# A change to a kernel

A Trainium2 kernel in raw Bass. Each change is traced through the code before it is run; then its result is given, and at the end why.

## The inputs

From the reference program:

~~~python
kernel_name = 'mk_xattn_ffn_d1_seqx_r2_2f3fee'
~~~

The reference program's inputs, by name, type and shape:

~~~text
x: float32 [8, 1024, 512]
ctx_1024: float32 [8, 1024, 512]
L0_xattn_igate_w: float32 [8, 1536]
L0_xattn_igate_b: float32 [8]
L0_xattn_fgate_w: float32 [8, 1536]
L0_xattn_fgate_b: float32 [8]
L0_xattn_norm_w: float32 [512]
L0_ffn_w_gate: float32 [1408, 512]
L0_ffn_w_up: float32 [1408, 512]
L0_ffn_w_down: float32 [512, 1408]
~~~

## The kernel

This version passes the check below. Parts that the changes do not touch are left out, as marked.

~~~python
from contextlib import ExitStack
import numpy as np
import concourse.bass as bass
from concourse import mybir
ALU = mybir.AluOpType
ACT = mybir.ActivationFunctionType
AX = mybir.AxisListType
F32 = mybir.dt.float32
F16 = mybir.dt.float16
BF16 = mybir.dt.bfloat16
I32 = mybir.dt.int32
P = 128
# ... lines 13 to 22 left out
class Tile:
# ... lines 24 to 37 left out
    def done(self, back=0, k=1):
        return k * (self.first - back + 1)
    def of(self, k, i):
        return k * self.first + i + 1
    def dma(self, ring, back=0):
        return 16 * ((self.first - back) // ring + 1)
# ... lines 44 to 49 left out
def mlstm_fp4_ffn(nc, x, ctx_in, ig_w, ig_b, fg_w, fg_b, norm_w, w_gate, w_up, w_down, out):
    B, S, E = x.shape
    NH = ig_w.shape[0]
    DH = E // NH
    I = w_gate.shape[0]
    NT = B * S // P
    EC = E // P
    IC = I // P
    HC = NH // 2
    DA = DH + 1
    S2 = P // 2
# ... lines 61 to 66 left out
    max_dram = nc.dram_tensor("max_dram", [NT // 4, GR * S2], F32, kind="Internal").ap()
    xh_dram = nc.dram_tensor("xh_dram", [2, P, E], F32, kind="Internal").ap()
    warp_dram = nc.dram_tensor("warp_dram", [NT // 4, 3 * QR * S2], F32, kind="Internal").ap()
    def tokens(dram, t):
        return dram[2 * t.p:2 * t.p + 2, t.chunk * S2:(t.chunk + 1) * S2, :]
    with ExitStack() as stack:
# ... lines 73 to 96 left out
        f_abs = sb("f_abs", [GR, S2]); f_exp = sb("f_exp", [GR, S2]); f_log = sb("f_log", [GR, S2]); f_neg = sb("f_neg", [GR, S2])
        ig = sb("ig", [GR, S2])
        F = sb("F", [GR, S2])
        mw = sb("mw", [GR, 2, S2])
        mc = sb("mc", [GR, 2])
        rows = sb("rows", [P, 2, S2])
        cols = sb("cols", [P, 2, 4, QR])
        cn = sb("cn", [P, E])
        mb_D = sb("mb_D", [P, 2, NH, S2])
        mb = mb_D[:, 0]
        D = mb_D[:, 1].rearrange("p (r c) s -> p r c s", r=2)
        wb = sb("wb", [P, 2, HC, S2])
        xw = sb("xw", [P, 2, HC, S2])
        vc = [sb(f"vc{i}", [P, NH, DA]) for i in range(2)]
        vk = sb("vk", [P, NH, DA])
        St = [sb(f"St{i}", [P, 2, HC, DA]) for i in range(4)]
        uc = sb("uc", [P, NH, DA]); sq = sb("sq", [P, NH, DH]); un = sb("un", [P, NH, DH])
# ... lines 114 to 147 left out
        g_v = wb[0:32, :, :, :].rearrange("p b c s -> p (b c s)")
# ... lines 149 to 152 left out
        def xin(t):
            return xb[:, :] if t.first >= 4 else x1[t.first][:, :] if t.first < 2 else (sq, un)[t.first - 2][:, :, :].rearrange("p h d -> p (h d)")
# ... lines 155 to 170 left out
        def per_block(ap):
            return ap.unsqueeze(2).broadcast_to([ap.shape[0], ap.shape[1], BLOCK])
        def per_head(ap, n):
            return ap.unsqueeze(2).broadcast_to([ap.shape[0], ap.shape[1], n])
        def col(kind, t):
            b = NH * (t.slot % 4)
            return cols[:, t.slot // 4, kind, b:b + NH]
        def pair(t, n):
            b = 2 * ((t.parity * NP + n) % 2)
            return bank[b], bank[b + 1]
        def gates(t):
            bank = R2 if t.first < 8 else DOWN
            return bank[:, 0:2 * P], bank[:, 2 * P:2 * P + S2], bank[0:GR, 2 * P + S2:3 * P]
        RT = R2[:, 3 * P:4 * P]
        WROW = bank[3][:, 0:P]
        U = [b[:, 0:HC * DA].rearrange("p (c d) -> p c d", d=DA) for b in (R2, R0)]
        HALF = [slice(0, P // 2), slice(P // 2, P)]
        def state_sum(t, b):
            if b == 0:
                bk = R1[:, 0:HC * DA]
            elif t.first < 2:
                bk = bank[3][:, P:P + HC * DA]
            elif t.first < 4:
                bk = R0[:, 0:HC * DA]
            else:
                bk = pair(t.back(2), 1)[0][:, 0:HC * DA]
            return bk.rearrange("p (c d) -> p c d", d=DA)
        S_ = {n: sem("s_" + n) for n in (
            "fill", "const", "g_in", "g_sum", "gT_ps", "gT", "pick", "zero",
            "w_am", "w_wm", "w_row", "w_top", "w_all", "w_pw", "w_ws", "w_wi", "w_xn", "w_zb", "w_z", "w_t", "w_q", "w_qs", "w_tr", "w_hi", "w_lo",
            "x_in", "c_in", "cn_in", "mb_in", "wb_in", "max_out", "warp_out",
# ... lines 202 to 208 stand in the diff
            "ht", "hinv", "hp", "osc", "hs2",
            "h_lo0", "h_lo1", "h_lo2", "hqT0", "hqT1", "hqT2", "down0", "down1", "down2", "out")}
        s_wl = [[sem(f"s_wl{i}{b}") for b in range(WL[i])] for i in range(2)]
        s_wtr = [sem(f"s_wtr{i}") for i in range(4)]
        s_x1_in = [sem(f"s_x1_in{i}") for i in range(4)]
        s_xqT = [sem(f"s_xqT{i}") for i in range(2)]
        s_stored = [sem(f"s_stored{i}") for i in range(2)]
        s_gu, s_silu, s_h = ([S_[f"{k}{n}"] for n in range(NP)] for k in ("gu", "silu", "h"))
        s_C, s_uc = ([sem(f"s_{k}{n}") for n in range(2)] for k in ("C", "uc"))
        s_hx, s_hz, s_h_t, s_h_q, s_h_qs, s_h_hi = ([sem(f"s_{k}{n}") for n in range(NP)] for k in ("hx", "hz", "h_t", "h_q", "h_qs", "h_hi"))
        s_h_lo, s_hqT, s_down = ([S_[f"{k}{n}"] for n in range(NP)] for k in ("h_lo", "hqT", "down"))
        W_SRC = [lambda b: w_gate[b * P:(b + 1) * P, :], lambda b: w_up[b * P:(b + 1) * P, :],
                 lambda b: w_down[:, b * P:(b + 1) * P].rearrange("(j p) n -> p j n", p=P)]
        T = [Tile(n) for n in range(NT)]
        FIRST = 10
        PICKED = 6 + 16
        LAST = NT + 11
        END = NT + 7
        def turns(e, turn, last=LAST):
            for u in range(FIRST, last):
                turn(e, u)
        def final(t):
            return t.first == NT - 1
        def down_bank(t):
            return R0 if final(t) else DOWN
        block = stack.enter_context(nc.Block())
        def sp_stored(e, t):
# ... lines 236 to 284 left out
                    e.dma_start(cf[:, :].rearrange("p (k b q f) -> p b q k f", k=EC, b=2, f=SQ)[:, b, q], rows[b, q]).then_inc(S_["cz_in"], 16)
        def sp_mb_in(e, t):
            if t.at_start(0):
                e.wait_ge(S_["gT_ps"], 1)
            if t.has(1):
                e.wait_ge(S_["D"], t.done(1))
            e.wait_ge(S_["max_out"], t.dma(4))
            row = max_dram[t.chunk, :].rearrange("(k n r) -> k n r", k=2, n=4)[:, t.p, :]
            e.dma_start(mb[:, :, :].rearrange("p h s -> p (h s)"), row.unsqueeze(1).broadcast_to([2, S2, NH * S2])).then_inc(S_["mb_in"], 16)
        def sp_xqT(e, t):
            if t.at_start(0):
                e.wait_ge(S_["w_lo"], 2 * NG)
            if t.at_start(1):
                e.wait_ge(S_["w_ws"], 3)
                e.wait_ge(S_["w_wi"], 6 * len(PARTS))
            e.wait_ge(S_["x_lo"], t.done())
            if t.has(2):
                e.wait_ge(s_gu[2], t.done(2))
            e.dma_start_transpose(xqT[t.parity][:, :, :], xqs[:, :, :].rearrange("p s d -> p (s d)")).then_inc(s_xqT[t.parity], 16)
        def sp_rows_out(e, t):
            if t.slot % 4 == 3:
                e.wait_ge(S_["gate"], t.quads_of(3, 2))
                e.dma_start(max_dram[t.chunk, :].rearrange("(r s) -> r s", s=S2), mw[:, 0, :]).then_inc(S_["max_out"], 16)
                e.wait_ge(S_["warp"], t.quads())
                again = warp_dram[t.chunk, :].rearrange("(r s) -> r s", s=S2)
                e.dma_start(again[0:GR, :], mw[:, 1, :]).then_inc(S_["warp_out"], 16)
                e.dma_start(again[GR:GR + QR, :], mw[0:QR, 1, :]).then_inc(S_["warp_out"], 16)
        def sp_wb_in(e, t):
# ... lines 313 to 319 stand in the diff
                row = warp_dram[t.chunk, :].rearrange("(k n r i) -> k n r i", k=3, n=4, r=2)[par:par + 2, t.p, par, :]
                e.dma_start(wb[par * DH:(par + 1) * DH, :, :, :].rearrange("p b c s -> p (b c s)"),
                            row.unsqueeze(0).broadcast_to([DH, 2, HC * S2])).then_inc(S_["wb_in"], 16)
        def sp_cn_in(e, t):
            if t.has(1):
                e.wait_ge(S_["vc"], t.done(1))
                e.wait_ge(S_["st_mm"], t.done(1))
            to = cn[:, :].rearrange("p (c r d) -> p r c d", r=2, d=DH)
            rows = tokens(ctx_in, t).rearrange("b s (c r d) -> r b s c d", r=2, d=DH)
            e.dma_start(to[:, 0], rows[0]).then_inc(S_["cn_in"], 16)
            for b in range(2):
                e.dma_start(to[HALF[1 - b], 1], rows[1, b]).then_inc(S_["cn_in"], 16)
        def sp_w_in(e, m, b):
            if m == 2:
                e.wait_ge(S_["w_lo"], b + 1)
            dst = group(m, b) if m < 2 else group(m, b).rearrange("p (j n) -> p j n", j=EC)
            e.dma_start(dst, W_SRC[m](b)).then_inc(s_wl[m % 2][b * WL[m % 2] // NG], 16)
        def sp_w_T(e, b):
            e.wait_ge(S_["w_lo"], 2 * NG + b + 1)
            for half in range(2):
                e.dma_start_transpose(wdT[half][:, b, :].rearrange("p (j q) -> p j q", j=EC), wsp[b % 4][:, half, :]).then_inc(s_wtr[b % 4], 16)
        def sp_g_in(e):
            e.wait_ge(S_["fill"], 5)
            for k, (w, bias) in enumerate(((ig_w, ig_b), (fg_w, fg_b))):
                for par in range(2):
                    at = slice(NH * k + HC * par, NH * k + HC * (par + 1))
                    half = w.rearrange("(c r) e -> r c e", r=2)[par]
# ... lines 347 to 350 left out
            e.dma_start(nw[:, :, :].rearrange("p h d -> p (h d)"), norm_w.rearrange("(a e) -> a e", a=1).broadcast_to([P, E])).then_inc(S_["g_in"], 16)
# ... lines 352 to 422 left out
        def pe_gu(e, t, n):
# ... lines 424 to 428 left out
            if n == 0:
                e.wait_ge(s_xqT[t.parity], t.dma(2))
                if t.has(3) and t.back(-1).live(NT):
                    e.wait_ge(S_["St"], t.done(-1))
            if t.at_start(0) and n == 1:
                e.wait_ge(S_["St"], T[1].done())
# ... lines 435 to 438 left out
            for c in range(EC):
# ... lines 440 to 442 left out
                first, last = c == 0, c == EC - 1
                for k, (o, x, w) in enumerate(((g, hi, wgT[0]), (y, hi, wuT[0]), (g, hi, wgT[1]), (y, hi, wuT[1]), (g, lo, wgT[0]), (y, lo, wuT[0]))):
                    i = e.matmul(o[:, 0:width], x, w[:, c, n0:n0 + width], start=first and k < 2, stop=last and k >= 4)
            i.then_inc(s_gu[n], 1)
        def pe_qk(e, t):
# ... lines 448 to 452 left out
            if t.has(1):
                e.wait_ge(s_uc[0], t.done(1))
                e.wait_ge(s_uc[1], t.done(1))
                e.wait_ge(S_["St"], t.done(1))
            for c in range(HC):
                for b in range(2):
                    for par in range(2):
                        r = slice(par * DH, (par + 1) * DH)
                        i = e.matmul((R0, R1)[par][HALF[par ^ b], c * S2:(c + 1) * S2], cT[r, t.slot, c, HALF[b]], xT[r, t.slot, c, HALF[b]],
                                     start=True, stop=True)
            i.then_inc(S_["qk"], 1)
# ... lines 464 to 474 left out
        def pe_c_T(e, t):
            if t.at_start(0):
                e.wait_ge(S_["const"], 2)
            e.wait_ge(S_["c_in"], t.dma(1))
# ... lines 479 to 515 left out
        def pe_u(e, t):
# ... lines 517 to 526 left out
            if t.has(4):
                e.wait_ge(S_["St"], t.done(4))
            e.wait_ge(S_["xw"], t.done())
            e.wait_ge(s_C[0], t.done())
            def old(c, b):
                for par in range(2):
                    r = HALF[par]
                    i = e.matmul(U[par][HALF[b], c, :], xw[r, b, c, :], St[t.p][r, b, c, :], start=(c == 0), stop=False)
                return i
            def new(c, b):
                for k in range(2):
                    r, par = HALF[k], k ^ b
                    i = e.matmul(U[par][HALF[b], c, :], D[r, par, c, :], vc[t.parity][r, 2 * c + par, :], start=False, stop=(c == HC - 1))
                return i
            old(0, 1)
            for c in range(1, HC):
                i = old(c, 1)
                old(c - 1, 0)
            i.then_inc(S_["u_old"], 1)
            e.wait_ge(S_["vc"], t.done())
            e.wait_ge(s_C[1], t.done())
            old(HC - 1, 0)
            new(0, 0)
            new(1, 0)
            e.wait_ge(S_["u_old"], t.done())
            new(0, 1)
            for c in range(2, HC):
                new(c, 0)
                new(c - 1, 1)
            new(HC - 1, 1).then_inc(S_["u"], 1)
        def pe_st_mm(e, t):
# ... lines 558 to 560 left out
            e.wait_ge(S_["cn_in"], t.of(48, 47))
            e.wait_ge(S_["vk"], t.done())
# ... lines 563 to 566 left out
            for c in range(HC):
                for par in range(2):
                    for b in range(2):
                        h, r = 2 * c + par, HALF[par ^ b]
                        i = e.matmul(state_sum(t, b)[HALF[par], c, :], cn[r, h * DH:(h + 1) * DH], vk[r, h, :], start=True, stop=True)
            i.then_inc(S_["st_mm"], 1)
        def pe_down(e, t, n):
# ... lines 574 to 577 left out
            e.wait_ge(s_hqT[n], t.dma(1))
# ... lines 579 to 654 left out
        def act_D(e, t):
            e.wait_ge(S_["mb_in"], t.dma(1))
# ... lines 657 to 660 left out
            for par in range(2):
                for c in range(HC):
                    h = par * HC + c
                    i = e.activation(D[:, par, c, :], mb[:, h, :], ACT.Exp, bias=bias[:, h:h + 1], scale=-1.0)
            i.then_inc(S_["D"], 1)
        def act_cols(e, t):
            if t.slot % 4 == 3:
                half = t.slot // 4
                e.wait_ge(S_["row_T"], t.quads())
                if t.has(8):
                    e.wait_ge(S_["vk"], t.done(8))
                    e.wait_ge(S_["nrm"], t.back(8).of(4, 0))
# ... lines 673 to 677 left out
        def act_sq2(e, t):
            e.wait_ge(S_["nm2"], t.done())
            if t.has(1):
                e.wait_ge(S_["sq2"], t.of(2, -2))
# ... lines 682 to 690 left out
        def act_var2(e, t):
            e.wait_ge(S_["sq2"], t.of(2, 0))
# ... lines 693 to 695 left out
        def act_h_hi(e, t, n):
            n0, w = PIECES[n]
            e.wait_ge(s_h_qs[n], t.done())
            if t.has(1):
                e.wait_ge(s_hqT[n], t.dma(1, 1))
# ... lines 701 to 715 left out
        def act_xT(e, t):
            e.wait_ge(S_["x_T"], t.done())
            if t.has(8):
                e.wait_ge(S_["xw"], t.done(8))
                e.wait_ge(S_["qk"], t.done(8))
            e.mul(xT[:, t.slot, :, :].rearrange("p c s -> p (c s)"), R0[:, :], 0.125).then_inc(S_["xT"], 1)
        def act_cT(e, t):
            e.wait_ge(S_["c_T"], t.done())
            if t.has(8):
                e.wait_ge(S_["qk"], t.done(8))
            e.copy(cT[:, t.slot, :, :].rearrange("p c s -> p (c s)"), R1[:, :]).then_inc(S_["cT"], 1)
        def act_x_hi(e, t):
# ... lines 728 to 731 left out
            if t.has(1):
                e.wait_ge(s_xqT[(t.slot + 1) % 2], t.dma(2, 1))
# ... lines 734 to 744 left out
        def act_ln1_sum(e, t):
# ... lines 746 to 749 left out
            if t.has(1):
                e.wait_ge(S_["ln1"], t.of(4, -2))
            e.activation(junk[:, :], xin(t), ACT.Identity, accum_out=ss1[:, 0:1]).then_inc(S_["ln1"], 1)
        def act_ln1_mean(e, t):
            e.wait_ge(S_["ln1"], t.of(4, 0))
# ... lines 755 to 757 left out
        def act_ln1_sq(e, t):
            e.wait_ge(S_["ln1"], t.of(4, 1))
            e.activation(junk[:, :], xin(t), ACT.Square, bias=nm1[:, :], accum_out=ss1[:, 1:2]).then_inc(S_["ln1"], 1)
        def act_ln1_var(e, t):
            e.wait_ge(S_["ln1"], t.of(4, 2))
# ... lines 763 to 766 left out
        def act_xh(e, t):
            e.wait_ge(S_["ln1_nb"], t.done())
            e.wait_ge(S_["ln1"], t.of(4, 2))
# ... lines 770 to 790 left out
                e.wait_ge(S_["pick_mm"], t.quads())
                if t.has(4):
                    e.wait_ge(S_["gate"], t.quads_of(3, 1, 4))
                e.copy(ig[:, :], gates(t)[1][0:GR, :]).then_inc(S_["gr"], 1)
        def act_f_exp(e, t):
            if t.slot % 4 == 3:
                e.wait_ge(S_["gr"], t.quads_of(4, 0))
                e.activation(f_exp[:, :], f_abs[:, :], ACT.Exp, scale=-1.0).then_inc(S_["f"], 1)
        def act_f_log(e, t):
            if t.slot % 4 == 3:
                e.wait_ge(S_["f"], t.quads_of(2, 0))
                if t.has(4):
                    e.wait_ge(S_["gate"], t.quads_of(3, 0, 4))
                e.activation(f_log[:, :], f_exp[:, :], ACT.Ln, bias=1.0).then_inc(S_["f"], 1)
        def act_hz(e, t, n):
            if t.at_start(0):
                for i in range(4):
                    e.wait_ge(s_wtr[i], 32 * len(range(i, NG, 4)))
            n0, w = PIECES[n]
            e.wait_ge(s_hx[n], t.done())
            if t.has(1):
                e.wait_ge(s_h_q[n], t.done(1))
            e.activation(hz[:, n0:n0 + w], hx[:, n0:n0 + w], ACT.Abs, scale=FP4_ONE).then_inc(s_hz[n], 1)
        def act_warp(e, t):
            if t.at_start(3):
                e.wait_ge(S_["zero"], 1)
            if t.slot % 4 == 3:
                half = t.slot // 4
# ... lines 819 to 825 stand in the diff
                e.wait_ge(S_["pick"], PICKED)
            e.wait_ge(S_["u"], t.done())
            if t.has(1):
                e.wait_ge(S_["sq"], t.done(1))
                e.wait_ge(S_["nrm"], t.of(4, -3))
                e.wait_ge(S_["un"], t.done(1))
            e.copy(uc[:, :, :].rearrange("p (c r) d -> p r c d", r=2)[:, k], U[k]).then_inc(s_uc[k], 1)
        def act_sq(e, t):
            if t.at_start(0):
                e.wait_ge(S_["xh"], T[2].done())
            e.wait_ge(s_uc[0], t.done())
            e.wait_ge(s_uc[1], t.done())
            if t.has(1):
                e.wait_ge(S_["vr"], t.done(1))
            e.activation(sq[:, :, :], uc[:, :, 0:DH], ACT.Square, scale=DH ** -0.5).then_inc(S_["sq"], 1)
        def act_g_T(e):
            e.wait_ge(S_["gT_ps"], 1)
            e.copy(gT[:, :, :].rearrange("p c m -> p (c m)"), R2[:, 0:2 * EC * 32]).then_inc(S_["gT"], 1)
        def act_w_z(e, m, b):
            n = m * NG + b
            e.wait_ge(S_["w_xn"], n + 1)
            if n == 2 * NG:
                e.wait_ge(S_["w_lo"], n)
            elif n >= 2:
                e.wait_ge(S_["w_q"], n - (3 if m == 2 and not in_psum(n) else 1))
            if not in_psum(n):
                e.activation(wz[n % 4], group(m, b), ACT.Abs, scale=FP4_ONE).then_inc(S_["w_z"], 1)
                return
# ... lines 854 to 955 left out
            act_w_hi(e, 2, 7); act_w_hi(e, 2, 8); act_f_abs(e, T[7]); act_f_neg(e, T[7]); act_w_z(e, 2, 10); act_silu(e, T[0], 1); act_ln1_sum(e, T[8])
            act_ln1_mean(e, T[8]); act_x_hi(e, T[1]); act_mean(e, T[7]); act_ig(e, T[7]); act_silu(e, T[0], 2); e.preload_act_table_set(EXP_LN)
            act_f_exp(e, T[7]); act_uc(e, T[2], 0); act_uc(e, T[2], 1); act_ln1_sq(e, T[8]); act_w_hi(e, 2, 9); act_w_hi(e, 2, 10); act_f_log(e, T[7])
            act_D(e, T[3]); act_ln1_var(e, T[8]); act_sq(e, T[2]); act_warp(e, T[7]); act_xh(e, T[8]); act_silu(e, T[1], 0); act_hz(e, T[0], 0)
            act_hz(e, T[0], 2); act_xT(e, T[8]); act_ln1_sum(e, T[9]); act_ln1_mean(e, T[9]); act_hz(e, T[0], 1); act_h_hi(e, T[0], 0); act_nm2(e, T[2])
            act_sq2(e, T[2]); act_x1c(e, T[2]); act_var2(e, T[2]); act_ln1_sq(e, T[9]); act_ln1_var(e, T[9]); act_cT(e, T[8]); act_silu(e, T[1], 1)
            act_h_hi(e, T[0], 1); act_xh(e, T[9]); act_h_hi(e, T[0], 2); act_silu(e, T[1], 2); act_cols(e, T[7]); act_xz(e, T[2]); act_uc(e, T[3], 0)
            act_uc(e, T[3], 1); act_sq(e, T[3]); act_x_hi(e, T[2]); act_ln1_sum(e, T[10]); act_ln1_mean(e, T[10]); act_ln1_sq(e, T[10]); act_D(e, T[4])
            act_ln1_var(e, T[10])
        def act_end(e):
            a, z = T[NT - 2], T[NT - 1]
            act_hz(e, a, 1); act_hz(e, a, 0); act_h_hi(e, a, 0); act_hz(e, a, 2); act_h_hi(e, a, 1); act_silu(e, z, 0); act_h_hi(e, a, 2)
            act_hz(e, z, 0); act_silu(e, z, 1); act_silu(e, z, 2); act_hz(e, z, 1); act_h_hi(e, z, 0); act_h_hi(e, z, 1); act_hz(e, z, 2); act_h_hi(e, z, 2)
        @block.scalar
        def _(e):
            act_start(e)
            turns(e, act_turn, END)
            act_end(e)
        def pool_sch(e, t):
            e.wait_ge(S_["ve"], t.done())
            if t.has(1):
                e.wait_ge(S_["hn"], t.done(1))
            e.tensor_tensor(sch[:, :], ve[:, :], mhalf[:, :], ALU.pow).then_inc(S_["sch"], 1)
        def pool_mask(e, t, k):
            e.wait_ge(S_["D"], t.done())
            if k == 0:
                e.wait_ge(S_["mask"], t.of(2, 0))
# ... lines 983 to 993 stand in the diff
            e.wait_ge(S_["hs2"], t.done())
            e.tensor_tensor(blocks(hx[:, n0:n0 + w]), blocks(hx[:, n0:n0 + w]),
                            per_block(hs2[:, n0 // BLOCK:(n0 + w) // BLOCK]), ALU.mult).then_inc(s_h_qs[n], 1)
        def pool_rs2(e, t):
            e.wait_ge(S_["sq2"], t.of(2, 1))
            if t.has(1):
                e.wait_ge(S_["xs"], t.done(1))
                e.wait_ge(S_["sd2"], t.done(1))
            e.tensor_tensor(rs2[:, :], ss2[:, 1:2], mhalf[:, 0:1], ALU.pow).then_inc(S_["rs2"], 1)
        def pool_vc(e, t):
            if t.at_start(0):
                e.wait_ge(S_["zero"], 1)
            e.wait_ge(S_["cn_in"], t.of(48, 47))
            e.wait_ge(S_["cols"], t.quads())
            if t.has(2):
                e.wait_ge(S_["u"], t.done(2))
            e.tensor_tensor(vc[t.parity][:, :, 0:DH].rearrange("p (c r) d -> p r c d", r=2),
                            cn[:, :].rearrange("p (c r d) -> p r c d", r=2, d=DH),
                            per_head(col(1, t), DH).rearrange("p (r c) d -> p r c d", r=2), ALU.subtract).then_inc(S_["vc"], 1)
        def pool_vk(e, t):
            e.wait_ge(S_["vc"], t.done())
            if t.has(1):
                e.wait_ge(S_["st_mm"], t.done(1))
            e.tensor_tensor(vk[:, :, :].rearrange("p (c r) d -> p r c d", r=2), vc[t.parity][:, :, :].rearrange("p (c r) d -> p r c d", r=2),
                            per_head(col(3, t), DA).rearrange("p (r c) d -> p r c d", r=2), ALU.mult).then_inc(S_["vk"], 1)
        def pool_xw(e, t):
            e.wait_ge(S_["wb_in"], t.of(32, 31))
# ... lines 1021 to 1023 left out
            e.tensor_tensor(xw[:, :, :, :], xT[:, t.slot, :, :].rearrange("p c (b s) -> p b c s", b=2), wb[:, :, :, :], ALU.mult).then_inc(S_["xw"], 1)
        def pool_x_qs(e, t):
            e.wait_ge(S_["x_q"], t.done())
            e.wait_ge(S_["xs"], t.done())
            e.tensor_tensor(blocks(xn[:, :]), blocks(xn[:, :]), per_block(xs[:, :]), ALU.mult).then_inc(S_["x_qs"], 1)
        def pool_ln1_rs(e, t):
            e.wait_ge(S_["ln1"], t.of(4, 3))
            if t.has(1):
                e.wait_ge(S_["xh"], t.done(1))
            e.tensor_tensor(rs1[:, :], ss1[:, 2:3], mhalf[:, 0:1], ALU.pow).then_inc(S_["ln1_rs"], 1)
        def pool_ln1_nb(e, t):
            e.wait_ge(S_["ln1_rs"], t.done())
            e.tensor_tensor(nb1[:, :], nm1[:, :], rs1[:, :], ALU.mult).then_inc(S_["ln1_nb"], 1)
        def pool_hx(e, t, n):
            n0, w = PIECES[n]
            e.wait_ge(S_["hinv"], t.of(1, n) if final(t) else t.done())
            if t.has(1):
                e.wait_ge(s_h_lo[n], t.done(1))
            e.tensor_tensor(blocks(hx[:, n0:n0 + w]), blocks(hb[:, n0:n0 + w]),
                            per_block(hinv[:, n0 // BLOCK:(n0 + w) // BLOCK]), ALU.mult).then_inc(s_hx[n], 1)
        def pool_un(e, t):
            if t.at_start(0):
                e.wait_ge(S_["g_in"], 16 * 13)
                e.wait_ge(S_["xh"], T[3].done())
            e.wait_ge(s_uc[0], t.done())
            e.wait_ge(s_uc[1], t.done())
            if t.has(1):
                e.wait_ge(S_["x1"], t.done(1))
            e.tensor_tensor(un[:, :, :], uc[:, :, 0:DH], nw[:, :, :], ALU.mult).then_inc(S_["un"], 1)
        def pool_fill(e):
# ... lines 1054 to 1057 left out
            for par in range(2):
                means = g_xc[:, E:2 * E].rearrange("m (c r d) -> m r c d", r=2, d=DH)[:, par]
                e.affine_select(out=means, in_=means, compare_op=ALU.not_equal, fill=1.0 / DH, base=-2 * NH - HC * par,
                                pattern=[[-1, HC], [0, DH]], channel_multiplier=1).then_inc(S_["fill"], 1)
# ... lines 1062 to 1067 left out
        def pool_pick(e):
# ... lines 1069 to 1075 left out
            for k in range(2):
                for b in range(2):
                    for two in range(2):
                        for par in range(2):
                            to = pick[:, k, b, :].rearrange("p (q k n r c) -> p q k n r c", q=3, k=2, n=4, r=2)
                            e.tensor_scalar(to[:, :, par ^ b, 2 * two + k, par, :],
                                            spot[two].rearrange("p (q r c) -> p q r c", q=3, r=2)[:, :, par, :], 1.0, None, ALU.mult).then_inc(S_["pick"], 1)
        def pool_zero(e):
            for i in range(4):
                e.memset(St[i][:, :, :, :], 0.0)
            for i in range(2):
                e.memset(vc[i][:, :, DH:DA], 1.0)
            e.memset(mc[:, :], NEGINF).then_inc(S_["zero"], 1)
        def pool_w_xn(e, m, b):
            e.wait_ge(S_["w_wi"], 2 * len(PARTS) * m + 2 * (1 if b < PARTS[0][1] else 2))
            e.tensor_tensor(blocks(group(m, b)), blocks(group(m, b)), per_block(wi[:, b * GB:(b + 1) * GB]), ALU.mult).then_inc(S_["w_xn"], 1)
        def pool_w_qs(e, m, b):
            e.wait_ge(S_["w_q"], m * NG + b + 1)
            e.wait_ge(S_["w_ws"], m + 1)
            e.tensor_tensor(blocks(group(m, b)), blocks(group(m, b)), per_block(ws[:, b * GB:(b + 1) * GB]), ALU.mult).then_inc(S_["w_qs"], 1)
        def pool_turn(e, u):
            tn = Tile(u + 1)
            t6 = Tile(u - 6)
            t7 = Tile(u - 7)
            t8 = Tile(u - 8)
            t9 = Tile(u - 9)
            if t9.live(NT):
                pool_hx(e, t9, 0)
            if t6.live(NT):
                pool_mask(e, t6, 1)
            if t7.live(NT):
                pool_rs2(e, t7)
            if t6.live(NT):
                pool_mask(e, t6, 0)
            if t9.live(NT):
                pool_h_qs(e, t9, 0)
                pool_hx(e, t9, 2)
            if t6.live(NT):
                pool_vc(e, t6)
            if t9.live(NT):
                pool_h_qs(e, t9, 1)
            if t6.live(NT):
                pool_xw(e, t6)
            if t9.live(NT):
# ... lines 1120 to 1126 stand in the diff
                pool_sch(e, t6)
                pool_un(e, t6)
            if tn.live(NT):
                pool_ln1_rs(e, tn)
                pool_ln1_nb(e, tn)
            if t8.live(NT):
                pool_hx(e, t8, 1)
        def pool_start(e):
            pool_pick(e); pool_fill(e); pool_zero(e); pool_w_xn(e, 0, 0); pool_w_xn(e, 0, 1); pool_ln1_rs(e, T[0]); pool_ln1_nb(e, T[0]); pool_w_xn(e, 0, 2)
            pool_w_xn(e, 0, 3); pool_ln1_rs(e, T[1]); pool_ln1_nb(e, T[1]); pool_w_xn(e, 0, 4); pool_w_xn(e, 0, 5); pool_ln1_rs(e, T[2]); pool_w_qs(e, 0, 0)
            pool_w_xn(e, 0, 6); pool_w_qs(e, 0, 1); pool_w_xn(e, 0, 7); pool_ln1_nb(e, T[2]); pool_w_qs(e, 0, 2); pool_w_qs(e, 0, 3); pool_w_xn(e, 0, 8)
            pool_w_qs(e, 0, 4); pool_ln1_rs(e, T[3]); pool_w_xn(e, 0, 9); pool_ln1_nb(e, T[3]); pool_w_xn(e, 0, 10); pool_w_qs(e, 0, 5); pool_w_xn(e, 1, 0)
            pool_w_qs(e, 0, 6); pool_w_qs(e, 0, 7); pool_w_qs(e, 0, 8); pool_w_xn(e, 1, 1); pool_w_xn(e, 1, 2); pool_w_qs(e, 0, 9); pool_w_xn(e, 1, 3)
            pool_w_qs(e, 0, 10); pool_ln1_rs(e, T[4]); pool_ln1_nb(e, T[4]); pool_w_xn(e, 1, 4); pool_w_xn(e, 1, 5); pool_w_qs(e, 1, 0); pool_w_xn(e, 1, 6)
# ... lines 1141 to 1156 stand in the diff
            pool_hx(e, z, 1); pool_h_qs(e, z, 0); pool_h_qs(e, z, 1); pool_hx(e, z, 2); pool_h_qs(e, z, 2)
        @block.gpsimd
        def _(e):
            pool_start(e)
            turns(e, pool_turn, END)
            pool_end(e)
        def dve_out(e, t):
            e.wait_ge(s_down[2], t.done())
            e.wait_ge(S_["osc"], t.done())
            if t.has(2):
                e.wait_ge(s_stored[t.parity], t.dma(2, 2))
            e.scalar_tensor_tensor(ob[t.parity][:, :], down_bank(t)[:, :], osc[:, :], x1[t.slot % 4][:, :], ALU.mult, ALU.add).then_inc(S_["out"], 1)
        def dve_hn(e, t):
            e.wait_ge(S_["sch"], t.done())
            e.wait_ge(S_["un"], t.done())
            e.tensor_tensor(un[:, :, :], un[:, :, :], per_head(sch[:, :], DH), ALU.mult).then_inc(S_["hn"], 1)
        def dve_x1(e, t):
            e.wait_ge(S_["hn"], t.done())
            e.wait_ge(s_x1_in[t.slot % 4], t.dma(4))
            if t.has(1):
                e.wait_ge(S_["nm2"], t.done(1))
            e.scalar_tensor_tensor(x1[t.slot % 4][:, :], un[:, :, :].rearrange("p h d -> p (h d)"), 1.0, x1[t.slot % 4][:, :],
                                   ALU.mult, ALU.add, accum_out=sum2[:, :]).then_inc(S_["x1"], 1)
        def dve_h_t(e, t, n):
            n0, w = PIECES[n]
            e.wait_ge(s_hz[n], t.done())
            e.scalar_tensor_tensor(hx[:, n0:n0 + w], hz[:, n0:n0 + w], MAGIC, hx[:, n0:n0 + w], ALU.max, ALU.add).then_inc(s_h_t[n], 1)
# ... lines 1184 to 1187 left out
        def dve_osc(e, t):
            e.wait_ge(S_["hp"], t.of(4, 2))
            if t.has(1):
                e.wait_ge(S_["out"], t.done(1))
            e.tensor_scalar(osc[:, :], hpw[:, :], 2.0 ** -11, wfix[:, 2:3], ALU.mult, ALU.mult).then_inc(S_["osc"], 1)
        def dve_C(e, t, par):
            e.wait_ge(S_["qk"], t.done())
            e.wait_ge(S_["mask"], t.of(2, 1))
            e.tensor_tensor(D[:, par, :, :].rearrange("p c s -> p (c s)"), (R0, R1)[par][:, 0:HC * S2],
                            D[:, par, :, :].rearrange("p c s -> p (c s)"), ALU.mult).then_inc(s_C[par], 1)
        def dve_h(e, t, n):
# ... lines 1199 to 1202 left out
            e.scalar_tensor_tensor(hb[:, n0:n0 + w], pair(t, n)[1][:, 0:w], wfix[:, 1:2], sl[:, n0:n0 + w], ALU.mult, ALU.mult).then_inc(s_h[n], 1)
# ... lines 1204 to 1211 left out
        def dve_sd2(e, t):
            e.wait_ge(S_["rs2"], t.done())
            e.tensor_scalar(sd2[:, :], ss2[:, 1:2], rs2[:, :], TIE * 1e-12 * XS, ALU.mult, ALU.mult).then_inc(S_["sd2"], 1)
        def dve_xs(e, t):
# ... lines 1216 to 1219 left out
            e.tensor_scalar(xs[:, :], xam[:, :], rs2[:, :], 6.0 * XS * 1e-12, ALU.mult, ALU.max).then_inc(S_["xs"], 1)
        def dve_xt(e, t):
            e.wait_ge(S_["sd2"], t.done())
            e.wait_ge(S_["xam"], t.done())
            e.tensor_scalar(xt[:, :], xam[:, :], TIE / 6, sd2[:, :], ALU.mult, ALU.max).then_inc(S_["xi"], 1)
        def dve_xi(e, t):
            e.wait_ge(S_["xi"], t.of(2, 0))
# ... lines 1227 to 1231 left out
        def dve_xn(e, t):
            e.wait_ge(S_["xi"], t.of(2, 1))
            e.tensor_tensor(blocks(xn[:, :]), blocks(xn[:, :]), per_block(xi[:, :]), ALU.mult).then_inc(S_["xn"], 1)
        def dve_x_t(e, t):
            e.wait_ge(S_["xz"], t.done())
            e.scalar_tensor_tensor(xn[:, :], xz[:, :], MAGIC, xn[:, :], ALU.max, ALU.add).then_inc(S_["x_t"], 1)
# ... lines 1238 to 1243 left out
        def dve_ht(e, t):
            e.wait_ge(S_["ham"], t.of(3, 2))
            e.tensor_scalar(ht[:, :], ham[:, :], TIE / 6, TIE * 1e-12, ALU.mult, ALU.max).then_inc(S_["ht"], 1)
        def dve_ht_piece(e, t, n):
            n0, w = PIECES[n]
            at = slice(n0 // BLOCK, (n0 + w) // BLOCK)
            e.wait_ge(S_["ham"], t.of(3, n))
            e.tensor_scalar(ht[:, at], ham[:, at], TIE / 6, TIE * 1e-12, ALU.mult, ALU.max).then_inc(S_["ht"], 1)
        def dve_hinv_piece(e, t, n):
            n0, w = PIECES[n]
            at = slice(n0 // BLOCK, (n0 + w) // BLOCK)
            e.wait_ge(S_["ht"], t.of(1, n))
# ... lines 1256 to 1258 left out
        def dve_hs(e, t):
            e.wait_ge(S_["ham"], t.of(3, 2))
            e.tensor_scalar(hs[:, :], ham[:, :], 1.0 / 6, 1e-12, ALU.mult, ALU.max).then_inc(S_["hp"], 1)
# ... lines 1262 to 1267 left out
        def dve_hm(e, t):
            e.wait_ge(S_["hp"], t.of(4, 0))
            e.tensor_reduce(hm[:, :], hs[:, :], AX.X, ALU.max).then_inc(S_["hp"], 1)
        def dve_hpw(e, t):
            e.wait_ge(S_["hp"], t.of(4, 1))
# ... lines 1273 to 1275 left out
        def dve_hr(e, t):
            e.wait_ge(S_["hp"], t.of(4, 2))
            e.reciprocal(hr[:, :], hpw[:, :]).then_inc(S_["hp"], 1)
        def dve_hs2(e, t):
            e.wait_ge(S_["hp"], t.of(4, 3))
# ... lines 1281 to 1283 left out
            e.tensor_scalar(hs2[:, :], hs[:, :], hr[:, :], 2.0 ** 11, ALU.mult, ALU.mult).then_inc(S_["hs2"], 1)
        def dve_F(e, t):
            if t.slot % 4 == 3:
# ... lines 1287 to 1290 left out
                e.tensor_tensor_scan(F[:, :], f_neg[:, :], f_log[:, :], 0.0, ALU.add, ALU.add).then_inc(S_["gate"], 1)
        def dve_a(e, t):
            if t.slot % 4 == 3:
# ... lines 1294 to 1297 left out
                e.tensor_tensor(rows[0:GR, 0, :], ig[:, :], F[:, :], ALU.add).then_inc(S_["gate"], 1)
        def dve_M(e, t):
            if t.at_start(3):
                e.wait_ge(S_["zero"], 1)
            if t.slot % 4 == 3:
                half = t.slot // 4
                e.wait_ge(S_["gate"], t.quads_of(3, 1))
                if t.has(4):
                    e.wait_ge(S_["max_out"], t.dma(4, 4))
                    e.wait_ge(S_["warp"], t.quads(4))
                    e.wait_ge(S_["mc"], t.quads(4))
                e.tensor_tensor_scan(mw[:, 0, :], rows[0:GR, 0, :], rows[0:GR, 0, :], mc[:, half:half + 1], ALU.max, ALU.max).then_inc(S_["gate"], 1)
        def dve_row3(e, t):
            if t.slot % 4 == 3:
                e.wait_ge(S_["gate"], t.quads_of(3, 2))
                if t.has(4):
                    e.wait_ge(S_["row_T"], t.quads(4))
                e.tensor_tensor(rows[0:GR, 1, :], F[:, :], mw[:, 0, :], ALU.subtract).then_inc(S_["row34"], 1)
        def dve_row4(e, t):
            if t.slot % 4 == 3:
                e.wait_ge(S_["gate"], t.quads_of(3, 2))
                if t.has(4):
                    e.wait_ge(S_["row_T"], t.quads(4))
                e.tensor_scalar(rows[GR:2 * GR, 1, :], rows[0:GR, 0, :], mw[:, 0, S2 - 1:S2], None, ALU.subtract).then_inc(S_["row34"], 1)
        def dve_mc(e, t):
            if t.slot % 4 == 3:
                half = 1 - t.slot // 4
                e.wait_ge(S_["warp"], t.quads())
                e.tensor_tensor(mc[:, half:half + 1], mw[:, 0, S2 - 1:S2], F[:, S2 - 1:S2], ALU.subtract).then_inc(S_["mc"], 1)
# ... lines 1327 to 1336 stand in the diff
            e.wait_ge(s_uc[1], t.done())
            e.wait_ge(S_["cols"], t.quads())
            if t.has(1):
                e.wait_ge(S_["nrm"], t.of(4, -2))
            w3 = col(2, t).rearrange("p (r c) -> p c r", r=2)
            e.scalar_tensor_tensor(nr[:, :].rearrange("p (c r) -> p c r", r=2), uc[:, :, DH].rearrange("p (c r) -> p c r", r=2),
                                   -1.0, w3, ALU.mult, ALU.max).then_inc(S_["nrm"], 1)
        def dve_nr(e, t):
            e.wait_ge(S_["nrm"], t.of(4, 0))
            e.tensor_tensor(nr[:, :], uc[:, :, DH], nr[:, :], ALU.max).then_inc(S_["nrm"], 1)
        def dve_nq(e, t):
            e.wait_ge(S_["nrm"], t.of(4, 1))
            if t.has(1):
                e.wait_ge(S_["nrm"], t.of(4, -1))
            e.tensor_scalar(nq[:, :], nr[:, :], EPS_BACKEND, EPS_NORM ** 0.5, ALU.add, ALU.mult).then_inc(S_["nrm"], 1)
        def dve_n2(e, t):
            e.wait_ge(S_["nrm"], t.of(4, 2))
            if t.has(1):
                e.wait_ge(S_["ve"], t.done(1))
            e.tensor_tensor(n2[:, :], nq[:, :], nq[:, :], ALU.mult).then_inc(S_["nrm"], 1)
        def dve_vr(e, t):
            e.wait_ge(S_["sq"], t.done())
            if t.has(1):
                e.wait_ge(S_["ve"], t.done(1))
            e.tensor_reduce(vr[:, :], sq[:, :, :], AX.X, ALU.add).then_inc(S_["vr"], 1)
        def dve_ve(e, t):
            e.wait_ge(S_["vr"], t.done())
            e.wait_ge(S_["nrm"], t.of(4, 3))
            if t.has(1):
                e.wait_ge(S_["sch"], t.done(1))
            e.tensor_tensor(ve[:, :], vr[:, :], n2[:, :], ALU.add).then_inc(S_["ve"], 1)
        def dve_g_sum(e):
            e.wait_ge(S_["g_in"], 16 * 13)
            e.tensor_tensor(g_xc[:, E:2 * E], g_xc[:, E:2 * E], g_v, ALU.add).then_inc(S_["g_sum"], 1)
            e.tensor_scalar(g_xc[:, 0:E], g_xc[:, 0:E], 8.0, None, ALU.mult).then_inc(S_["g_sum"], 1)
# ... lines 1372 to 1375 left out
        def dve_w_wi(e, m, k):
# ... lines 1377 to 1381 left out
            e.tensor_scalar(wi[:, at], wam[m][:, at], TIE / 6, TIE * 1e-12, ALU.mult, ALU.max).then_inc(S_["w_wi"], 1)
# ... lines 1383 to 1394 left out
        def dve_w_pw(e, m):
# ... lines 1396 to 1398 left out
            e.tensor_scalar(wpw[:, :], WROW[:, 0:1], 1.0 / 6, 1e-12, ALU.mult, ALU.max).then_inc(S_["w_pw"], 1)
# ... lines 1400 to 1402 left out
            e.tensor_scalar(wfix[:, m:m + 1], wpw[:, :], 2.0 ** -11 / (6.0 * XS if m < 2 else 1.0), None, ALU.mult)
            e.reciprocal(wr[:, 0:1], wpw[:, :]).then_inc(S_["w_pw"], 1)
            e.wait_ge(S_["w_pw"], 4 * m + 3)
            e.tensor_scalar(wr[:, 1:2], wr[:, 0:1], 2.0 ** 11 / 6, None, ALU.mult)
            e.tensor_scalar(wr[:, 2:3], wr[:, 0:1], 2.0 ** 11 * 1e-12, None, ALU.mult).then_inc(S_["w_pw"], 1)
        def dve_w_ws(e, m):
# ... lines 1409 to 1411 left out
            e.tensor_scalar(ws, wam[m], wr[:, 1:2], wr[:, 2:3], ALU.mult, ALU.max).then_inc(S_["w_ws"], 1)
        def dve_w_t(e, m, b):
            n = m * NG + b
            e.wait_ge(S_["w_z"], n + 1)
            e.scalar_tensor_tensor(group(m, b), wzp(n), MAGIC, group(m, b), ALU.max, ALU.add).then_inc(S_["w_t"], 1)
# ... lines 1417 to 1426 left out
        def dve_xT(e, t):
# ... lines 1428 to 1430 left out
            e.wait_ge(S_["xw"], t.done(8))
            e.wait_ge(S_["qk"], t.done(8))
            e.transpose(xT[:, t.slot, :, :].rearrange("p c s -> p (c s)"), xzb[:, :]).then_inc(S_["xT"], 1)
        def dve_cT(e, t):
# ... lines 1435 to 1437 left out
            e.wait_ge(S_["qk"], t.done(8))
# ... lines 1439 to 1601 left out
~~~

## The check

Each version is built for the chip and then run in the instruction-level simulator with its race detector on. The run must end, and the outputs must be finite and agree with the reference within bounds. A version can fail by a data race, a semaphore race, a deadlock, NaN or inf, wrong values, a read of memory that it has not written, or a refusal by the build. The simulator fills memory that was never written with NaN and refuses most reads of bytes that still belong to an earlier tile.

## Change 1, to the kernel above

~~~diff
--- before.py
+++ after.py
@@ -202,7 +202,7 @@
             "ln1", "ln1_rs", "ln1_nb", "xh", "x_T", "c_T", "xT", "cT", "cz_in", "xh_out", "xz_in",
             "gate_mm", "gpart", "pick_mm", "gr", "f", "gate", "warp",
             "row34", "mc", "row_T", "cols",
-            "D", "mask", "xw", "vc", "vk", "qk", "u_old", "u", "st_mm", "St_old", "St", "sq", "un",
+            "D", "mask", "xw", "vc", "vk", "qk", "u_old", "u", "st_mm", "St", "sq", "un",
             "nrm", "vr", "ve", "sch", "hn", "x1",
             "nm2", "x1c", "sq2", "rs2", "sd2", "xam", "xi", "xs", "xn", "xz", "x_t", "x_q", "x_qs", "x_hi", "x_lo",
             "gu0", "gu1", "gu2", "silu0", "silu1", "silu2", "h0", "h1", "h2", "ham",
@@ -313,7 +313,7 @@
             if t.at_start(0):
                 e.wait_ge(S_["g_sum"], 2)
             if t.has(1):
-                e.wait_ge(S_["St_old"], t.done(1))
+                e.wait_ge(S_["St"], t.done(1))
                 e.wait_ge(S_["xw"], t.done(1))
             e.wait_ge(S_["warp_out"], 2 * t.dma(4))
             for par in range(2):
@@ -819,7 +819,7 @@
                 e.wait_ge(S_["gate"], t.quads_of(3, 2))
                 if t.has(4):
                     e.wait_ge(S_["mc"], t.quads(4))
-                    e.wait_ge(S_["warp_out"], t.dma(4, 4))
+                    e.wait_ge(S_["warp_out"], 2 * t.dma(4, 4))
                 e.activation(mw[:, 1, :], mw[:, 0, :], ACT.Exp, bias=mc[:, half:half + 1], scale=-1.0).then_inc(S_["warp"], 1)
         def act_uc(e, t, k):
             if t.at_start(0):
@@ -983,11 +983,6 @@
             part = mb_D[0:S2 * (k + 1), 1, :, :]
             e.affine_select(out=part, in_=part, compare_op=ALU.is_ge, fill=0.0, base=S2 * k,
                             pattern=[[0, NH], [1, S2]], channel_multiplier=-1).then_inc(S_["mask"], 1)
-        def pool_St_old(e, t):
-            e.wait_ge(S_["wb_in"], t.of(32, 31))
-            e.wait_ge(S_["u"], t.done())
-            last = wb[:, :, :, S2 - 1].unsqueeze(3).broadcast_to([P, 2, HC, DA])
-            e.tensor_tensor(St[t.p][:, :, :, :], St[t.p][:, :, :, :], last, ALU.mult).then_inc(S_["St_old"], 1)
         def pool_h_qs(e, t, n):
             n0, w = PIECES[n]
             e.wait_ge(s_h_q[n], t.done())
@@ -1120,7 +1115,6 @@
                 pool_h_qs(e, t9, 2)
             if t6.live(NT):
                 pool_vk(e, t6)
-                pool_St_old(e, t6)
             if t7.live(NT):
                 pool_x_qs(e, t7)
             if t6.live(NT):
@@ -1141,16 +1135,16 @@
             pool_w_xn(e, 1, 7); pool_ln1_rs(e, T[5]); pool_w_qs(e, 1, 1); pool_w_xn(e, 1, 8); pool_w_qs(e, 1, 2); pool_xw(e, T[0]); pool_mask(e, T[0], 1)
             pool_mask(e, T[0], 0); pool_ln1_nb(e, T[5]); pool_vc(e, T[0]); pool_w_xn(e, 1, 9); pool_w_xn(e, 1, 10); pool_w_qs(e, 1, 3); pool_w_qs(e, 1, 4)
             pool_w_qs(e, 1, 5); pool_w_xn(e, 2, 0); pool_vk(e, T[0]); pool_w_xn(e, 2, 1); pool_w_qs(e, 1, 6); pool_w_qs(e, 1, 7); pool_w_xn(e, 2, 2)
-            pool_w_xn(e, 2, 3); pool_St_old(e, T[0]); pool_un(e, T[0]); pool_vc(e, T[1]); pool_w_qs(e, 1, 8); pool_w_qs(e, 1, 9); pool_ln1_rs(e, T[6]); pool_vk(e, T[1])
+            pool_w_xn(e, 2, 3); pool_un(e, T[0]); pool_vc(e, T[1]); pool_w_qs(e, 1, 8); pool_w_qs(e, 1, 9); pool_ln1_rs(e, T[6]); pool_vk(e, T[1])
             pool_ln1_nb(e, T[6]); pool_mask(e, T[1], 1); pool_xw(e, T[1]); pool_w_xn(e, 2, 4); pool_w_qs(e, 1, 10); pool_mask(e, T[1], 0); pool_sch(e, T[0])
-            pool_w_xn(e, 2, 5); pool_w_xn(e, 2, 6); pool_w_xn(e, 2, 7); pool_St_old(e, T[1]); pool_rs2(e, T[0]); pool_w_qs(e, 2, 0); pool_w_qs(e, 2, 1); pool_un(e, T[1])
+            pool_w_xn(e, 2, 5); pool_w_xn(e, 2, 6); pool_w_xn(e, 2, 7); pool_rs2(e, T[0]); pool_w_qs(e, 2, 0); pool_w_qs(e, 2, 1); pool_un(e, T[1])
             pool_mask(e, T[2], 1); pool_x_qs(e, T[0]); pool_mask(e, T[2], 0); pool_w_qs(e, 2, 2); pool_w_xn(e, 2, 8); pool_sch(e, T[1]); pool_ln1_rs(e, T[7]); pool_w_qs(e, 2, 3)
             pool_vc(e, T[2]); pool_ln1_nb(e, T[7]); pool_w_qs(e, 2, 4); pool_w_qs(e, 2, 5); pool_w_xn(e, 2, 9); pool_rs2(e, T[1])
             pool_w_qs(e, 2, 6); pool_w_qs(e, 2, 7); pool_vk(e, T[2]); pool_w_xn(e, 2, 10); pool_w_qs(e, 2, 8); pool_x_qs(e, T[1]); pool_xw(e, T[2])
-            pool_w_qs(e, 2, 9); pool_w_qs(e, 2, 10); pool_St_old(e, T[2]); pool_un(e, T[2]); pool_mask(e, T[3], 1); pool_ln1_rs(e, T[8]); pool_ln1_nb(e, T[8]); pool_hx(e, T[0], 2)
+            pool_w_qs(e, 2, 9); pool_w_qs(e, 2, 10); pool_un(e, T[2]); pool_mask(e, T[3], 1); pool_ln1_rs(e, T[8]); pool_ln1_nb(e, T[8]); pool_hx(e, T[0], 2)
             pool_hx(e, T[0], 0); pool_mask(e, T[3], 0); pool_hx(e, T[0], 1); pool_sch(e, T[2]); pool_h_qs(e, T[0], 0); pool_rs2(e, T[2]); pool_h_qs(e, T[0], 1)
             pool_ln1_rs(e, T[9]); pool_ln1_nb(e, T[9]); pool_h_qs(e, T[0], 2); pool_vc(e, T[3]); pool_xw(e, T[3]); pool_vk(e, T[3]); pool_x_qs(e, T[2])
-            pool_St_old(e, T[3]); pool_un(e, T[3]); pool_sch(e, T[3]); pool_hx(e, T[1], 1); pool_ln1_rs(e, T[10]); pool_ln1_nb(e, T[10])
+            pool_un(e, T[3]); pool_sch(e, T[3]); pool_hx(e, T[1], 1); pool_ln1_rs(e, T[10]); pool_ln1_nb(e, T[10])
         def pool_end(e):
             a, z = T[NT - 2], T[NT - 1]
             pool_hx(e, a, 0); pool_h_qs(e, a, 0); pool_hx(e, a, 2); pool_h_qs(e, a, 1); pool_h_qs(e, a, 2); pool_hx(e, z, 0)
@@ -1327,10 +1321,12 @@
         def dve_St(e, t):
             if t.at_start(0):
                 e.wait_ge(S_["zero"], 1)
-            e.wait_ge(S_["St_old"], t.done())
+            e.wait_ge(S_["wb_in"], t.of(32, 31))
+            e.wait_ge(S_["u"], t.done())
             e.wait_ge(S_["st_mm"], t.done())
             for b in range(2):
-                i = e.tensor_tensor(St[t.p][:, b, :, :], state_sum(t, b), St[t.p][:, b, :, :], ALU.add)
+                for c in range(HC):
+                    i = e.scalar_tensor_tensor(St[t.p][:, b, c, :], St[t.p][:, b, c, :], wb[:, b, c, S2 - 1:S2], state_sum(t, b)[:, c, :], ALU.mult, ALU.add)
             i.then_inc(S_["St"], 1)
         def dve_nr_neg(e, t):
             e.wait_ge(s_uc[0], t.done())
~~~

### Trace

1. The diff, in order.
   - Semaphore table: `St_old` goes, `St` stays.
   - `sp_wb_in`: the wait before refilling `wb` moves from `St_old` to `St`, at `t.done(1)`.
   - `act_warp`: the `warp_out` wait doubles, `t.dma(4, 4)` to `2 * t.dma(4, 4)`.
   - `pool_St_old` is deleted, with its waits on `wb_in` and `u`, its in-place multiply of `St[t.p]` and its increment.
   - `pool_turn`: one call goes after `pool_vk`. `pool_start`: the calls for T[0] to T[3] go.
   - `dve_St`: waits on `wb_in`, `u` and `st_mm`; two adds become 2·HC `scalar_tensor_tensor` instructions over `St`, `wb` and `state_sum`, with one increment on the last.

2. Name check. The old increment was in `pool_St_old`, and the waits in `sp_wb_in` and `dve_St`. All three change together, and five calls vanish: one in the turn, four in the start. The printed new code has no user of `S_["St_old"]`.

3. Arithmetic. Old: `St = St * wb[..., S2-1]`, then `St = sum + St`. New: in0 is `St[t.p][:, b, c, :]`, op0 multiplies by `wb[:, b, c, S2 - 1:S2]`, op1 adds `state_sum(t, b)[:, c, :]`. The old broadcast used the same wb element for each (partition, b, c). Is any slice missed? `R0[:, :]` is copied into xT of HC·128 columns, so a 512-column bank gives HC = 4, NH = 8, E = 512, with DH = 64 and DA = 65. b in 0..1 and c in 0..3 give eight slices of 65, which cover all of `[P, 2, 4, 65]`. The value is the same recurrence.

4. Legality. in0 and out are fp32 SBUF [128, 65], the scalar is fp32 SBUF [128, 1], in1 is fp32 PSUM [128, 65] with step 1. The Trainium skill's page on PSUM allows a VectorE instruction one tensor input from PSUM, and there is one. All operands start at partition 0, so there is no quadrant mismatch. The sum ends within a bank: 4·65 = 260 columns, or 128 + 260 = 388 in `bank[3]`. Legal.

5. Is wb landed when VectorE reads it? `t.of(32, 31)` is 32·first + 32. Each tile issues two DMAs of 16: 32 for tile 0, 192 for tile 5, 32·NT for the last. The next tile's DMAs cannot start before `St` of this tile, so later increments cannot fill an early count. For tile 0, the gate values held in `g_v` are replaced only after `g_sum` 2, a kept wait. Closed.

6. Is wb overwritten under a reader? Its readers are `pool_xw(t)` and now `dve_St(t)`. `sp_wb_in(t+1)` waits `xw` t+1 and `St` t+1 increments. The `St` increment sits on the eighth instruction. VectorE is strict FIFO by the skill's PSUM page, with a flush before the next op, by the skill's VectorE page, and the old pair also signalled only from its last op. The eight touch disjoint slices, so none reads another's output. No write overlaps a read.

7. `St[t.p]` against TensorE. `pe_u(t)` reads it in `old(c, b)`. The new `dve_St` waits `S_["u"] >= t.done()`, an increment on the last matmul of `pe_u`, after all the old products. The read of the value left by tile t-4 on VectorE: `pe_u(t)` waits `St` `t.done(4)` before running and `dve_St(t)` waits on `u(t)`, so the producer is complete. For tiles 0 to 3 the reader needs `pool_zero`: tile 0 waits `zero` 1, and that increment comes on the last memset. The other three follow on the same queue. Does the memset increment cover the earlier memsets across Q7 cores? Each core runs its own partitions in sequence, and completion needs all eight. Closed.

8. Waits lost with the removed block. GpSimd previously passed `u(t)` before `pool_un(t)`. `pool_un` waits both `s_uc`, and `act_uc` waits `u`. `pool_vc` has its own `u` `t.done(2)`. `pool_vk(t+1)` waits `st_mm`. `pool_xw(t+1)` overwrites `xw` read by `pe_u(t)`: part of its waits is left out, yet its printed `wb_in` wait for t+1 now implies `St(t)`, which implies `u(t)`. `pool_mask(t+1)` waits `D` from `act_D`, whose guards are partly left out. `wb_in` of t+1 used to carry `u(t)` and still does, more strongly.

9. PSUM. `dve_St` holds R1 and the second bank longer, in eight reads. `pe_qk(t+1)` writes R0 and R1 after `St` `t.done(1)`. `pe_gu` keeps `s St` `t.done(-1)` for the pair bank, with the early `T[1]` case kept. All hang on the `St` increment, which is still last, so length alone opens no conflict.

10. The `act_warp` wait. A quad's `sp_rows_out` adds 32. Tile 3: `has(4)` is false. Tile 7: `dma(4, 4)` = 16·(3//4 + 1) = 16, doubled 32, and quad 0 supplies exactly 32. Tile 11: 16·(7//4 + 1) = 32, doubled 64, supplied by two quads. Tile 15: 96, three quads. Reachable, and stronger than before: it covers both DMAs that read `mw[:, 1, :]`. The next quad's DMAs wait on its own `warp`, so they cannot contribute.

11. Does the later release of wb close a cycle? `wb_in(t+1)` needs `St(t)`, which needs `st_mm(t)`, `u(t)`, `wb_in(t)`. `st_mm(t)` needs `vk(t)` and `cn_in(t)`, none of them from tile t+1. On GpSimd, `pool_xw(T[1])` comes after `vk(T[0])` and `vk(T[1])`, and `vk(T[1])` already waits `st_mm` of tile 0. For T[2] and T[3] the earlier `vk` also precede `xw`. Steady turn: `xw(t6)` follows `vk` of the preceding turn. A cycle would need VectorE, up to and including the waits of `dve_St(t)`, or an engine that it waits for, directly or through others, to want `pool_xw(t+1)` or the transfers of `sp_wb_in(t+1)` themselves, or work queued behind `pool_xw(t+1)` or behind `sp_wb_in(t+1)` on SP. `pe_qk(t+1)` already demands `St(t)`. The full VectorE and SP orders are left out, so this stays a residual possibility and not a finding.

12. Forecast. The riskiest new access is VectorE's read of `wb` inside `dve_St`; it is closed by `wb_in` at 32·(first+1) before it and by the `St` wait in `sp_wb_in` after it. Printed lines show no race, no value change and no illegal operand. A queue-order deadlock through the later `wb` release is the main remaining risk. A pass is expected.

Verdict before the run: it passes the check (chance of passing: 82 in 100).

### Result

The version passed the check. It also gave the right result on a Trainium2 chip.

## Why change 1 passed

A near version deadlocked:

~~~text
DeadlockException: Deadlock detected!
simulate(): machine quiescent with 14 timeline(s) still parked — deadlock:
  Core 0: SP waits for DVE, DVE waits for SP.
  Core 0: SP is stuck at I-158 (EventSemaphore, just before kernel.py:321): s_St (Sem163) is 0 and must be >= 1. DVE I-26166 (TensorScalarPtr, kernel.py:1329) would add 1, but comes 8 instructions after I-26158, where DVE is stuck; 63 more instructions would add to it.
  Core 0: DVE is stuck at I-26158 (EventSemaphore, just before kernel.py:1329): s_wb_in (Sem129) is 32 and must be >= 64. SP I-159 (DMACopy, kernel.py:321) would add 16, but comes 1 instruction after I-158, where SP is stuck; 125 more instructions would add to it.
[cut]
~~~

From that version to this one:

~~~diff
--- before.py
+++ after.py
@@ -1322,5 +1322,5 @@
             if t.at_start(0):
                 e.wait_ge(S_["zero"], 1)
-            e.wait_ge(S_["wb_in"], t.of(64, 63))
+            e.wait_ge(S_["wb_in"], t.of(32, 31))
             e.wait_ge(S_["u"], t.done())
             e.wait_ge(S_["st_mm"], t.done())
~~~

The easiest place to break was the threshold of the new wait in `dve_St`, since `sp_wb_in` now waits for `St` before it refills `wb`. SP issues two DMAs of 16 per tile. `of(k, i)` returns `k * self.first + i + 1`, so `t.of(32, 31)` is 32·first + 32: 32 for tile 0, exactly what that tile's own pair supplies. The wait is met without any later tile's refill. Only then does `St` rise, and SP passes `e.wait_ge(S_["St"], t.done(1))`, which is 1 for tile 1.

The near version had `t.of(64, 63)`, 64 for tile 0. The message shows both halves: DVE is stuck with `s_wb_in` at 32 needing 64, and SP I-159, which would add 16, sits behind I-158, stuck with `s_St` at 0 needing 1. DVE I-26166 would add that 1 but comes after the stuck I-26158.

The rule, from the code and the message, is that a consumer's threshold may count only the transfers that do not themselves wait for that consumer. The same pair of waits orders the data: the `wb` scalars have landed before VectorE reads them, and the refill follows the last of the eight reads. The product is unchanged, and each instruction has one tensor input from PSUM, as the skill's PSUM page allows.

The trace in hindsight. The forecast was right. Step 5 decided it: 32 for tile 0 and 192 for tile 5 recount correctly, and step 6 supplied the refill's wait on `St`. Step 10's 32, 64 and 96 also hold.

Step 6 says "a flush before the next op, by the skill's VectorE page". That page says a next op that is not held starts earlier, and that the DRAIN is not a data-visibility fence. The argument does not need it to separate the data, because the eight outputs are disjoint.

Step 3 inferred HC = 4 from a bank width, and step 8 left part of `pool_xw` and the `act_D` guards open. Step 11's residual deadlock doubt, over queue orders left out, is settled by the pass for the simulated run; the chip run also gave the right result.

To carry over. When a consumer takes over a wait on a DMA semaphore and the refill is made to wait for that consumer, compute the first tile's threshold and check that the transfers issued before that refill reach it exactly.
